# A change to a kernel

A Trainium2 kernel in raw Bass. Each change is traced through the code before it is run; then its result is given, and at the end why.

## The inputs

From the reference program:

~~~python
kernel_name = 'mk_gnn_preln_d4_gnn_r8_3b8757'
~~~

The reference program's inputs, by name, type and shape:

~~~text
x: float32 [12500, 32]
src: int32 [400000]
dst: int32 [400000]
edge_attr_3: float32 [400000, 3]
edge_attr_32: float32 [400000, 32]
edge_attr_5: float32 [400000, 5]
edge_weight1: float32 [400000, 1]
L1_gnn_Wq: float32 [32, 32]
L1_gnn_Wk: float32 [32, 32]
L1_gnn_Wv: float32 [32, 32]
L1_gnn_Wo: float32 [32, 32]
L2_gnn_W: float32 [32, 32]
L3_gnn_W: float32 [6, 8, 8]
~~~

## The kernel

This version passes the check below. Parts that the changes do not touch are left out, as marked.

~~~python
from contextlib import ExitStack
import math
import numpy as np
import concourse.bass as bass
from concourse import mybir
F32 = mybir.dt.float32
I32 = mybir.dt.int32
I16 = mybir.dt.int16
BF16 = mybir.dt.bfloat16
F32R = mybir.dt.float32r
ALU = mybir.AluOpType
ACT = mybir.ActivationFunctionType
AX_X = mybir.AxisListType.X
P = 128
D = 32
G = 4
J = 25
CH = D * J
RING = 5
# ... lines 20 to 22 left out
BIG = 1.0e30
# ... lines 24 to 30 left out
START = 1
HALF = CH // 2
M_COL, Z_COL = D, D + D // 2
LAYER3_TERMS = [(0, 0), (0, 1)] + [(c, i) for c in (1, 2, 3) for i in (2, 3, 4)] + [(c, 5) for c in range(4, 9)]
def gnn_kernel(nc, x_in, src_c, src_pe, dst_c, dst_w, pattern_c, sh_c, wq, wk, wv, wo, w2, w3,
               c_ones, c_tri, c_group, c_iota, c_half, c_sel, c_expand, c_coupling, c_target, out):
    KT = x_in.shape[1]
    NCH = src_c.shape[0]
    TURNS = NCH // RING
    PIECES = KT // PT
    N_PAD = KT * P
    GE = NCH * CH
    E = G * GE
    PC = PT * D
    H1 = KT // H0
    KEYS = PE_MAX * (NCH + 2)
    assert NCH % RING == 0 and KT % PT == 0 and all(sum(PE_COLS[l]) % b[l] == 0 for l in range(LAYERS) for b in (TILE_BUFS, BIT_BUFS))
    assert all(len(set(PE_COLS[l])) == 1 and PE_COLS[l][0] % TILE_BUFS[l] == 0 for l in range(LAYERS))
    h_table = nc.dram_tensor("h_table", [N_PAD, D], F32, kind="Internal").ap()
# ... lines 50 to 55 stand in the diff
    sums_chunks = sums.rearrange("(c p j) f -> c p (j f)", p=P, j=J)
    attn_chunks = attn.rearrange("(c p j) f -> c p (j f)", p=P, j=J)
    with ExitStack() as ctx:
        def sb(name, shape, dt=F32):
            return ctx.enter_context(nc.sbuf_tensor(name, shape, dt))
        def sem(name):
            return ctx.enter_context(nc.semaphore(name))
        def sems(name, n=RING):
            return [sem(f"{name}{r}") for r in range(n)]
        xs = sb("xs", [P, KT, D])
        end_row = sb("end_row", [P, KT], I32)
        begin_row = sb("begin_row", [P, KT], I32)
        part_mask = sb("part_mask", [P, 4, KT])
        part_mean = sb("part_mean", [P, 4, KT])
        counts = sb("counts", [P, KT])
        border = sb("border", [P, 3, 2 * D])
        ln = sb("ln", [P, 4, PT])
        aw = sb("aw", [P, 6, PT])
        idx = sb("idx", [P, RING, J], I32)
        first_idx = sb("first_idx", [G, 1], I32)
        first_q = sb("first_q", [G, D])
# ... lines 77 to 82 stand in the diff
        keys = sb("keys", [P, RING, PE_MAX * P], I16)
        h0_of = sb("h0_of", [P, KEYS], I16)
        h0_mask = sb("h0_mask", [P, PE_MAX, H0])
        tile_rows = sb("tile_rows", [P, H0 * D])
        target = sb("target", [P, H1, 2], I16)
        one_hots = [sb(f"one_hot{b}", [P, H1, P], F32R) for b in range(max(TILE_BUFS))]
        bit_hots = [sb(f"bit_hot{b}", [P, H1, P], BF16)[:, :, :] for b in range(2)]
        work = sb("work", [P, 14, CH])
        (hT, qT, keep, qh, prod, u, d, Z, ph, O, mz_m, mz, nb, s_sb) = (work[:, k, :] for k in range(14))
        one_hot_lo = work[:, 5:7, :].rearrange("p a c -> p (a c)").bitcast(BF16).rearrange("p (j n) -> p j n", n=P)
        one_hot_hi = work[:, 7:9, :].rearrange("p a c -> p (a c)").bitcast(BF16)[:, 0:J * KT]\
            .rearrange("p (j n) -> p j n", n=KT)
# ... lines 95 to 101 stand in the diff
        weighted = [qT, qh, prod]
        bit_hots.append(nb[:, 0:H1 * P // 2].bitcast(BF16).rearrange("p (h n) -> p h n", n=P))
        spare = work[:, 13, 6 * PC - 3 * CH:CH]
        dst_t = spare[:, 0:RING * J].bitcast(I32).rearrange("p (r j) -> p r j", j=J)
        dst_parts = spare[:, RING * J:RING * J + 2 * J].bitcast(I32).rearrange("p (a j) -> p a j", j=J)
        dst_pairs = spare[:, RING * J + 2 * J:RING * J + 4 * J].bitcast(I16).rearrange("p (a j b) -> p a j b", j=J, b=2)
        part_bias = hT[:, 0:4 * KT].rearrange("p (a k) -> p a k", k=KT)
        ones, tri = mx[:, 0:P], mx[:, P:2 * P]
        group_ones = sb("group_ones", [P, P])
        iota = sb("iota", [P, P], I16)
        half = sb("half", [P, 3])
        sel = sb("sel", [P, SH, P], BF16)
# ... lines 114 to 122 left out
        eps = sb("eps", [P, 1])
# ... lines 124 to 131 left out
        early = work[:, 2:10, :].rearrange("p a c -> p (a c)")[:, 0:6 * KEYS].rearrange("p (a k) -> p a k", a=3)
        src_i, src_f = [early[:, k, :].bitcast(I32) for k in (0, 1)], [early[:, k, :] for k in (2, 1)]
        key_i16 = stage(P, -(-KEYS // 2)).bitcast(I16)[:, 0:KEYS]
        bd_q = sb("bd_q", [P, P])
        bd_vo = sb("bd_vo", [P, P])
        bd_w2 = sb("bd_w2", [P, P])
        bd_t = sb("bd_t", [P, SH, P])
        banks = [ctx.enter_context(nc.psum_tensor(f"bank{b}", [P, 512], F32)) for b in range(6)]
        bcast = banks[0:3]
        tile_banks = banks[3:6] + banks[0:2]
        node_ps = banks[5]
        acc = ctx.enter_context(nc.psum_tensor("acc", [P, 2, 512], F32))
        consts_loaded, weights_loaded, x_loaded = sem("consts_loaded"), sem("weights_loaded"), sem("x_loaded")
        zeros_ready, q_zeroed = sem("zeros_ready"), sem("q_zeroed")
        idx_loaded, dwin_loaded, edge_loaded = sems("idx_loaded"), sems("dwin_loaded"), sems("edge_loaded")
        dst_loaded = sems("dst_loaded")
        rows_gathered = [sems(f"rows_gathered{a}_") for a in range(2)]
# ... lines 149 to 157 stand in the diff
        shT_ready = sem("shT_ready")
        bcast_ready, weighted_ready, weighted_used = sems("bcast_ready", 3), sems("weighted_ready", 3), sems("weighted_used", 3)
        msg_copied = sem("msg_copied")
        mask_made = sem("mask_made")
        step = sem("step")
        h_ready, h_stored = sem("h_ready"), sems("h_stored", 2)
        q_ready, q_stored, q_scattered = sem("q_ready"), sem("q_stored"), sem("q_scattered")
        first_loaded, first_gathered, first_stored = sem("first_loaded"), sem("first_gathered"), sem("first_stored")
        node_index_ready, node_gathered = sem("node_index_ready"), sems("node_gathered", PIECES)
        border_loaded = sem("border_loaded")
        prep_lhs, prep_ps = sem("prep_lhs"), sem("prep_ps")
        var_ready, std_ready = sem("var_ready"), sem("std_ready")
        part_in, part_exp = sem("part_in"), sem("part_exp")
        mix_in, mix_ps, mix_out = sem("mix_in"), sem("mix_ps"), sem("mix_out")
        x_ready, x_stored = sem("x_ready"), sem("x_stored")
        block = ctx.enter_context(nc.Block())
        def use(l, t, more=0):
            return t + (l * TURNS + 1 + more)
# ... lines 176 to 193 left out
        def chunk_no(l, t, r, more=0):
            return t * RING + (l * NCH + r + 1 + more)
        @block.sync
        def _(sp):
# ... lines 198 to 208 left out
            sp.wait_ge(zeros_ready, 1)
            for g in range(G):
# ... lines 211 to 218 left out
                store_h(q)
            sp.wait_ge(keys_ready, 1)
            sp.dma_start(key_rows.rearrange("c k -> (c k)").rearrange("(p n) -> p n", p=P), key_i16).then_inc(keys_stored, 16)
            def load_keys(l, t, chunk):
                n = PE_COLS[l][chunk % RING] * P
                c = bass.ds(chunk if t is None else t * RING + chunk, 1)
                sp.dma_start(keys[:, chunk % RING, 0:n], key_rows[c, PE_MAX * P - n:PE_MAX * P].broadcast_to([P, n]))\
                    .then_inc(keys_loaded[chunk % RING], 16)
            for l in range(LAYERS):
                if l == 0:
# ... lines 229 to 234 stand in the diff
                    for r in range(RING):
# ... lines 236 to 245 stand in the diff
                            sp.dma_start(dst_t[:, r, :], dst_c[c].rearrange("o p j -> (o p) j")).then_inc(dst_loaded[r], 16)
                        if l == 1:
                            sp.wait_ge(first_stored, 16)
                            sp.wait_ge(edge_used[r], t + START)
                            sp.dma_start(edge_in[:, r, :], q_chunks[c].rearrange("o p c -> (o p) c")).then_inc(edge_loaded[r], 16)
                        if l == 3:
                            sp.wait_ge(edge_used[r], t + (TURNS + START))
                            sp.dma_start(edge_in[:, r, 0:J * SH], sh_c[c].rearrange("o p c -> (o p) c")).then_inc(edge_loaded[r], 16)
                        sp.wait_ge(one_hot_made, tile_no(one_hot_base, l, t, first_tile(l, max(r - 2, 0)) + START))
                        load_keys(l, t, r + 2)
                if l == 3:
                    sp.wait_ge(edge_used[0], 2 * TURNS + START)
                    sp.dma_start(edge_in[:, 0, 0:J * SH], sh_c[NCH]).then_inc(edge_loaded[0], 16)
                for r in range(RING):
                    sp.wait_ge(outs_stored[r], 16 * (l + 1) * TURNS + START)
                if l == 1:
                    last = attn_chunks[NCH - 1:NCH, D - 1:3 * D:D, (J - 1) * 2 * D:J * 2 * D]
                    sp.dma_start(border[:, :, :], last.broadcast_to([P, 3, 2 * D])).then_inc(border_loaded, 16)
                else:
                    last = sums_chunks[NCH - 1:NCH, D - 1:3 * D:D, (J - 1) * D:J * D]
                    sp.dma_start(border[:, :, 0:D], last.broadcast_to([P, 3, D])).then_inc(border_loaded, 16)
# ... lines 267 to 278 left out
        def _(pool):
            for l in range(LAYERS):
                if l == 1:
                    pool.wait_ge(q_zeroed, 16 * TURNS)
                    for q in range(PIECES):
                        pool.wait_ge(q_ready, q + 1)
                        for k in range(q * PT, (q + 1) * PT):
                            nc.gpsimd.indirect_dma_start(
                                out=q_edges[:, :], out_offset=bass.IndirectOffsetOnAxis(ap=begin_row[:, k:k + 1], axis=0),
# ... lines 288 to 290 left out
                    nc.gpsimd.indirect_dma_start(
                        out=first_q[:, :], out_offset=None, in_=q_table[:, :],
                        in_offset=bass.IndirectOffsetOnAxis(ap=first_idx[:, :], axis=0)).then_inc(first_gathered, 16)
# ... lines 294 to 298 left out
                with pool.Fori(0, TURNS) as t:
                    for r in range(RING):
                        pool.wait_ge(rows_used[r], use(l, t, START - 1))
                        pool.wait_ge(idx_loaded[r], use(l, t) * 16)
                        pool.sem_inc(chunk_begun, 1)
                        for j in range(J - PE_COLS[l][r]):
                            nc.gpsimd.indirect_dma_start(
                                out=rows[:, r, j * D:(j + 1) * D], out_offset=None, in_=h_table[:, :],
                                in_offset=bass.IndirectOffsetOnAxis(ap=idx[:, r, j:j + 1], axis=0)).then_inc(rows_gathered[l % 2][r], 16)
                if l == 0:
                    pool.wait_ge(node_index_ready, 1)
                for r in range(RING):
                    pool.wait_ge(outs_stored[r], 16 * (l + 1) * TURNS + START)
                table, width = (attn, 2 * D) if l == 1 else (sums, D)
                for k in range(KT):
                    nc.gpsimd.indirect_dma_start(
                        out=node_rows[:, k * width:(k + 1) * width], out_offset=None, in_=table[:, :],
# ... lines 316 to 322 stand in the diff
                nc.scalar.activation(ln[:, 2, :], ln[:, 1, :], ACT.Sqrt, bias=eps[:, :], scale=1.0 / D).then_inc(std_ready, 1)
            def mix_copy(n, scale):
                act.wait_ge(mix_ps, n + 1)
                nc.scalar.activation(nT[:, 1, :], node_ps[:, 0:PC], ACT.Copy, scale=scale).then_inc(mix_out, 1)
            def store(l, t, r, chunks, width):
                act.wait_ge(outs_ready[r], use(l, t))
                act.dma_start(chunks[bass.ds(t * RING + r, 1)].rearrange("o p c -> (o p) c"),
                              outs[:, r, 0:width]).then_inc(outs_stored[r], 16)
            def cast_one_hot(l, t, i):
                act.wait_ge(one_hot_made, tile_no(one_hot_base, l, t, i + 1 + START))
                nc.scalar.activation(one_hots[i % TILE_BUFS[l]][:, :, :], bit_hots[i % BIT_BUFS[l]], ACT.Copy).then_inc(one_hot_cast, 1)
            def cast_first(l):
                for i in range(PE_COLS[l][0] + TILE_BUFS[l]):
                    cast_one_hot(l, None, i)
            def cast_next(l, t, r, which):
                for i in tiles(l, r + 1, which):
                    cast_one_hot(l, t, i + TILE_BUFS[l])
            for q in range(PIECES):
                std(q)
            act.wait_ge(zeros_ready, 1)
            cast_first(0)
            with act.Fori(0, TURNS) as t:
# ... lines 345 to 350 stand in the diff
                std(PIECES + q)
                mix_copy(q, float(D) ** -0.5)
            cast_first(1)
# ... lines 354 to 361 stand in the diff
                    act.wait_ge(rise_ready, n)
                    nc.scalar.activation(d, rise, ACT.Relu, scale=-1.0).then_inc(p_in, 1)
                    nc.scalar.activation(u, rise, ACT.Relu).then_inc(decay_in, 1)
                    act.wait_ge(p_in, n)
                    nc.scalar.activation(d, d, ACT.Exp, scale=-1.0).then_inc(p_ready, 1)
                    act.wait_ge(decay_in, n)
                    nc.scalar.activation(u, u, ACT.Exp, scale=-1.0).then_inc(decay_ready, 1)
                    nc.scalar.activation(mz_m, mx[:, 1:CH + 1], ACT.Copy, scale=half[:, 0:1]).then_inc(mz_m_ready, 1)
                    cast_next(1, t, r, range(2, PE_MAX))
                    store(1, t, r, attn_chunks, 2 * CH)
# ... lines 372 to 377 left out
            with act.Fori(0, TURNS) as t:
                for r in range(RING):
                    cast_next(2, t, r, range(PE_MAX))
                    store(2, t, r, sums_chunks, CH)
# ... lines 382 to 385 left out
            with act.Fori(0, TURNS) as t:
                for r in range(RING):
                    cast_next(3, t, r, range(PE_MAX))
                    act.wait_ge(weighted_used[2], t * (6 * RING) + (6 * r + 6 + START))
                    nc.scalar.activation(s_sb.rearrange("p (a c) -> p a c", a=2), acc[:, :, 0:HALF], ACT.Copy).then_inc(msg_copied, 1)
                    store(3, t, r, sums_chunks, CH)
        @block.tensor
        def _(pe):
            for s in weighted_used:
                pe.sem_inc(s, START)
# ... lines 396 to 421 left out
            with pe.Fori(0, NCH) as c:
                gather_next(0, c, range(2))
                pe.wait_ge(one_hot_ready, c + (1 + START))
                pe.wait_ge(counts_added, c + START)
# ... lines 426 to 430 left out
            pe.wait_ge(counts_added, NCH + START)
# ... lines 432 to 439 left out
            with pe.Fori(0, NCH) as c:
                gather_next(1, c, range(PE_COLS[1][0]))
                pe.wait_ge(prod_ready, c + 1)
                pe.wait_ge(score_copied, c + START)
# ... lines 444 to 450 left out
            with pe.Fori(0, NCH) as c:
# ... lines 452 to 454 left out
            def spread(c, n):
                pe.wait_ge(weighted_ready[n % 3], c * 6 + (n // 3 + START))
# ... lines 457 to 461 left out
            def couple(c, n):
                pe.wait_ge(weighted_ready[n % 3], c * 6 + (n // 3 + 1 + START))
                if n == 0:
                    pe.wait_ge(msg_copied, c + START)
# ... lines 466 to 468 left out
            with pe.Fori(0, NCH) as c:
                gather_next(3, c, range(1))
                for n in range(3):
                    spread(c, n)
                gather_next(3, c, range(1, TILE_BUFS[3]))
                for n in range(2 * SH):
                    couple(c, n)
                    if n == SH - 2:
                        gather_next(3, c, range(TILE_BUFS[3], PE_COLS[3][0]))
                    if n + 3 < 2 * SH:
# ... lines 479 to 485 stand in the diff
                steps[0] += 1
                ins.then_inc(step, 1)
                v.wait_ge(step, steps[0])
            def by_edge(ap):
                return ap.rearrange("p (i j) -> p j i", j=J)
            def pairs(ap):
                return ap.rearrange("p a (n b) -> p a n b", b=2)
# ... lines 493 to 500 stand in the diff
            nc.vector.memset(bd_t[:, :, :], 0.0)
            link(nc.vector.memset(counts[:, :], 0.0))
            def layer_norm(n, q):
                x = xs[:, q * PT:(q + 1) * PT, :]
                xc = nt[:, 0, :].rearrange("p (k f) -> p k f", f=D)
                sq = nt[:, 1, :].rearrange("p (k f) -> p k f", f=D)
                link(nc.vector.reduce_sum(ln[:, 0, :], x, axis=AX_X))
                link(nc.vector.tensor_scalar(ln[:, 0, :], ln[:, 0, :], -1.0 / D, None, ALU.mult))
                link(nc.vector.tensor_tensor(xc, x, spread_over(ln[:, 0, :], D), ALU.add))
                link(nc.vector.tensor_tensor(sq, xc, xc, ALU.mult))
# ... lines 511 to 516 left out
                nc.vector.scalar_tensor_tensor(out=h.rearrange("p (k f) -> p k f", f=D), in0=xc, scalar=0.0,
                                               in1=spread_over(ln[:, 3, :], D), op0=ALU.max, op1=ALU.mult).then_inc(h_ready, 1)
# ... lines 519 to 529 left out
            link(nc.vector.tensor_scalar(src_f[1], src_f[0], 1.0 / H0, 0.5 / H0 - 0.5, ALU.mult, ALU.add))
            link(nc.vector.tensor_scalar(src_f[1], src_f[1], 2.0 ** 23 + 2.0 ** 22, None, ALU.add))
            link(nc.vector.tensor_scalar(src_f[1], src_f[1], -(2.0 ** 23 + 2.0 ** 22), None, ALU.add))
            link(nc.vector.scalar_tensor_tensor(out=src_f[0][:, KEYS:2 * KEYS], in0=src_f[1][:, KEYS:2 * KEYS], scalar=-float(H0),
                                                in1=src_f[0][:, KEYS:2 * KEYS], op0=ALU.mult, op1=ALU.add))
# ... lines 535 to 537 left out
            nc.vector.scalar_tensor_tensor(out=key_i16, in0=src_f[1][:, 0:KEYS], scalar=float(P), in1=src_f[0][:, 0:KEYS],
                                           op0=ALU.mult, op1=ALU.add).then_inc(keys_ready, 1)
            def make_one_hot(l, t, i):
# ... lines 541 to 545 left out
                nc.vector.tensor_tensor(pairs(bit_hots[i % BIT_BUFS[l]]),
                                        pairs(keys[:, chunk % RING, q * P:(q + 1) * P].unsqueeze(1)).broadcast_to(by_pair),
                                        target[:, :, :].unsqueeze(2).broadcast_to(by_pair), ALU.is_equal).then_inc(one_hot_made, 1)
            def mask_h0(l, t, chunk):
                n = PE_COLS[l][chunk % RING]
                at = chunk * PE_MAX + PE_MAX - n
                of = h0_of[:, bass.ds(at if t is None else t * (RING * PE_MAX) + at, n)]
                nc.vector.tensor_tensor(h0_mask[:, 0:n, :], of.unsqueeze(2).broadcast_to([P, n, H0]),
                                        iota[:, 0:H0].unsqueeze(1).broadcast_to([P, n, H0]), ALU.is_equal).then_inc(mask_made, 1)
            def pick(l, t, i):
                (chunk, q), b = place(l, i), i % TILE_BUFS[l]
                if q == 0:
                    mask_h0(l, t, chunk)
                    v.wait_ge(mask_made, (t * RING if t is not None else 0) + (l * (NCH + 1) + chunk + 1))
# ... lines 560 to 562 left out
                nc.vector.tensor_tensor(tile_rows[:, :].rearrange("p (h f) -> p h f", f=D),
                                        tile_banks[b][:, 0:H0 * D].rearrange("p (h f) -> p h f", f=D),
                                        spread_over(h0_mask[:, q, :], D), ALU.mult).then_inc(tile_used, 1)
# ... lines 566 to 581 left out
            v.wait_ge(weights_loaded, (5 + G) * 16)
# ... lines 583 to 589 left out
            for n, m in ((0, 0), (1, 2)):
                last = nc.vector.tensor_copy(w_t_wide[:, n, :].rearrange("p (g f) -> p g f", g=G),
                                             w_t[:, m:m + 1, :].broadcast_to([D, G, D]))
            last.then_inc(prep_lhs, 1)
            v.wait_ge(prep_ps, 1)
            for g in range(G):
# ... lines 596 to 599 left out
            seen = set()
            for n, (c, i) in enumerate(LAYER3_TERMS):
                to = t_tmp[:, :] if c in seen else t_sum[:, c, :]
                link(nc.vector.tensor_tensor(to, w3_full[:, i, :], coupling[:, n, :], ALU.mult))
                if c in seen:
                    link(nc.vector.tensor_tensor(t_sum[:, c, :], t_sum[:, c, :], t_tmp[:, :], ALU.add))
                seen.add(c)
            for g in range(G):
                q = slice(D * g, D * g + D)
# ... lines 609 to 620 stand in the diff
                    def then(ins, r=r, at=at, t=t):
# ... lines 622 to 628 stand in the diff
                    then(nc.vector.tensor_copy(dst_pairs[:, :, :, :], dst_parts[:, :, :].unsqueeze(3).broadcast_to([P, 2, J, 2])))
                    for to, of, n in ((one_hot_lo, 0, P), (one_hot_hi, 1, KT)):
                        last = nc.vector.tensor_tensor(pairs(to), dst_pairs[:, of, :, :].unsqueeze(2).broadcast_to([P, J, n // 2, 2]),
                                                       pairs(iota[:, 0:n].unsqueeze(1)).broadcast_to([P, J, n // 2, 2]), ALU.is_equal)
                    last.then_inc(one_hot_ready, 1)
                    pick_next(0, t, r, range(2))
                    wait_rows(0, t, r)
                    v.wait_ge(edge_loaded[r], use(0, t) * 16)
                    nc.vector.tensor_tensor(prod, rows[:, r, :], edge_in[:, r, :], ALU.mult).then_inc(rows_used[r], 1)
                    pick_next(0, t, r, range(2, 3))
# ... lines 639 to 646 stand in the diff
                    pick_next(0, t, r, range(5, PE_MAX))
                    v.wait_ge(counts_ready, chunk_no(0, t, r))
                    v.wait_ge(counts_added, t * RING + (r + START))
                    nc.vector.tensor_tensor(counts[:, :], counts[:, :], acc[:, 0, 0:KT], ALU.add).then_inc(counts_added, 1)
# ... lines 651 to 656 stand in the diff
            link(nc.vector.memset(a, 1.0))
            link(nc.vector.tensor_tensor_scan(e, a, b, 0.0, ALU.mult, ALU.add))
            link(nc.vector.tensor_tensor(e, e, b, ALU.subtract))
            link(nc.vector.tensor_tensor(end, e, acc[:, 0, 0:KT], ALU.add))
            link(nc.vector.tensor_tensor(begin, end, counts[:, :], ALU.subtract))
            link(nc.vector.tensor_scalar(ne, counts[:, :], 0.5, None, ALU.is_ge))
            link(nc.vector.tensor_copy(part_mask[:, 0, :], ne))
            for g in range(3):
                link(nc.vector.tensor_scalar(a, begin, float((g + 1) * GE) - 0.5, None, ALU.is_lt))
                link(nc.vector.tensor_scalar(b, end, float((g + 1) * GE) + 0.5, None, ALU.is_gt))
                link(nc.vector.tensor_tensor(part_mask[:, g + 1, :], a, b, ALU.mult))
            link(nc.vector.tensor_scalar(a, counts[:, :], 1.0, None, ALU.max))
            link(nc.vector.reciprocal(b, a))
            link(nc.vector.tensor_tensor(part_mean[:, :, :], part_mask[:, :, :],
                                         b.unsqueeze(1).broadcast_to([P, 4, KT]), ALU.mult))
            def row_of(edge):
                link(nc.vector.tensor_scalar(grp, edge, float(GE) - 0.5, None, ALU.is_gt))
                for g in range(2, G):
                    link(nc.vector.tensor_scalar(a, edge, float(g * GE) - 0.5, None, ALU.is_gt))
                    link(nc.vector.tensor_tensor(grp, grp, a, ALU.add))
                link(nc.vector.scalar_tensor_tensor(out=edge, in0=grp, scalar=-float(GE), in1=edge, op0=ALU.mult, op1=ALU.add))
                link(nc.vector.tensor_scalar(a, edge, 1.0 / CH, 0.5 / CH - 0.5, ALU.mult, ALU.add))
                link(nc.vector.tensor_scalar(a, a, 2.0 ** 23 + 2.0 ** 22, None, ALU.add))
                link(nc.vector.tensor_scalar(a, a, -(2.0 ** 23 + 2.0 ** 22), None, ALU.add))
                link(nc.vector.scalar_tensor_tensor(out=edge, in0=a, scalar=float((G - 1) * CH), in1=edge, op0=ALU.mult, op1=ALU.add))
                link(nc.vector.scalar_tensor_tensor(out=edge, in0=grp, scalar=float(CH), in1=edge, op0=ALU.mult, op1=ALU.add))
# ... lines 683 to 688 left out
            link(nc.vector.tensor_scalar(no, no, float(P), float(E), ALU.mult, ALU.add))
            link(nc.vector.tensor_scalar(no, no, half[:, 2:3], None, ALU.add))
            link(nc.vector.tensor_tensor(a, begin, no, ALU.subtract))
            link(nc.vector.tensor_tensor(a, a, ne, ALU.mult))
# ... lines 693 to 699 left out
            def parts_sum(rows_of_piece, weights):
                link(nc.vector.tensor_tensor(agg, rows_of_piece, spread_over(weights[:, 0, :], D), ALU.mult))
                for g in range(3):
                    link(nc.vector.tensor_tensor(part, spread_over(weights[:, g + 1, :], D),
                                                 border[:, g:g + 1, 0:D].broadcast_to([P, PT, D]), ALU.mult))
# ... lines 705 to 715 left out
                    v.wait_ge(border_loaded, 16 * (l + 1))
                    v.wait_ge(one_hot_cast, one_hot_base[l + 1])
                v.wait_ge(node_gathered[q], 16 * PT * (l + 1))
                return xs[:, q * PT:(q + 1) * PT, :], slice(q * PT, (q + 1) * PT)
            for q in range(PIECES):
                x, ks = node_start(0, q)
                parts_sum(piece(q), part_mean[:, :, ks])
                add_h(agg, q)
                link(nc.vector.tensor_tensor(x, x, agg, ALU.add))
                layer_norm(PIECES + q, q)
# ... lines 726 to 735 stand in the diff
                    def then(ins, r=r, at=at, t=t):
                        at[0] += 1
# ... lines 738 to 754 stand in the diff
                    then(nc.vector.tensor_tensor(rise, mx[:, 0:CH], nb, ALU.add))
                    nc.vector.tensor_tensor(rise, s_sb, rise, ALU.subtract).then_inc(rise_ready, 1)
                    pick_next(1, t, r, range(2, PE_MAX))
# ... lines 758 to 766 stand in the diff
                    v.wait_ge(outs_stored[r], t * 16 + (1 * TURNS * 16 + START))
                    row = outs[:, r, :].rearrange("p (j f) -> p j f", j=J)
                    then(nc.vector.transpose(row[:, :, 0:D], by_edge(O)))
                    nc.vector.transpose(row[:, :, D:2 * D], by_edge(mz)).then_inc(outs_ready[r], 1)
                    assert at[0] == per_chunk1
            steps[0] += NCH * per_chunk1
            link(nc.vector.tensor_scalar(part_bias, part_mask[:, :, :], BIG, -BIG, ALU.mult, ALU.add))
            for q in range(PIECES):
                x, ks = node_start(1, q)
                at_m, at_z = piece(q, 2 * D, D)[:, :, 0], piece(q, 2 * D, D)[:, :, Z_COL - M_COL]
                w, top, z = aw[:, 0:4, :], aw[:, 4, :], aw[:, 5, :]
                link(nc.vector.tensor_tensor(w[:, 0, :], at_m, part_mask[:, 0, ks], ALU.mult))
                link(nc.vector.tensor_tensor(w[:, 0, :], w[:, 0, :], part_bias[:, 0, ks], ALU.add))
                link(nc.vector.tensor_copy(top, w[:, 0, :]))
                for g in range(3):
                    link(nc.vector.scalar_tensor_tensor(out=w[:, g + 1, :], in0=part_mask[:, g + 1, ks], scalar=border[:, g, M_COL:M_COL + 1],
                                                        in1=part_bias[:, g + 1, ks], op0=ALU.mult, op1=ALU.add))
                    link(nc.vector.tensor_tensor(top, top, w[:, g + 1, :], ALU.max))
                nc.vector.tensor_tensor(w, w, top.unsqueeze(1).broadcast_to([P, 4, PT]), ALU.subtract).then_inc(part_in, 1)
                v.wait_ge(part_exp, q + 1)
                link(nc.vector.tensor_tensor(w, w, part_mask[:, :, ks], ALU.mult))
                link(nc.vector.tensor_tensor(z, w[:, 0, :], at_z, ALU.mult))
                for g in range(3):
                    link(nc.vector.scalar_tensor_tensor(out=z, in0=w[:, g + 1, :], scalar=border[:, g, Z_COL:Z_COL + 1], in1=z,
                                                        op0=ALU.mult, op1=ALU.add))
                link(nc.vector.tensor_scalar(z, z, Z_EPS, None, ALU.add))
                link(nc.vector.reciprocal(top, z))
                link(nc.vector.tensor_tensor(w, w, top.unsqueeze(1).broadcast_to([P, 4, PT]), ALU.mult))
                parts_sum(piece(q, 2 * D), w)
                link(mixed(PIECES + q, nt[:, 0, :], nt[:, 1, :]))
                add_h(part, q)
# ... lines 798 to 812 stand in the diff
                    def then(ins, r=r, at=at, t=t):
# ... lines 814 to 820 stand in the diff
                    v.wait_ge(rows_used[r], use(2, t, START))
                    plain_chunk(2, t, r, hT, then)
                    assert at[0] == per_chunk2
            steps[0] += NCH * per_chunk2
            for q in range(PIECES):
                x, ks = node_start(2, q)
                parts_sum(piece(q), part_mask[:, :, ks])
# ... lines 828 to 834 stand in the diff
                r1 = (r + 1) % RING
                v.wait_ge(edge_loaded[r1], 16 * (2 * TURNS + 1) if t is None else (t + (2 * TURNS + 1 + (r + 1) // RING)) * 16)
                sh_f = edge_in[:, r1, 0:J * SH].rearrange("p (j c) -> p j c", c=SH)
                then(nc.vector.tensor_copy(sh3[:, :, 0:SH], sh_f))
                nc.vector.tensor_tensor(sh_rest, sh_f, sh3[:, :, 0:SH], ALU.subtract).then_inc(edge_used[r1], 1)
                v.wait_ge(edge_used[r1], TURNS + 1 + START if t is None else t + (TURNS + 1 + (r + 1) // RING + START))
                then(nc.vector.tensor_copy(sh3[:, :, SH:2 * SH], sh_rest))
                then(nc.vector.tensor_tensor(sh3[:, :, 2 * SH:3 * SH], sh_rest, sh3[:, :, SH:2 * SH], ALU.subtract))
                if t is not None:
                    v.wait_ge(bcast_ready[2], t * (6 * RING) + 6 * (r + 1))
                nc.vector.transpose(by_edge(shT), sh_parts).then_inc(shT_ready, 1)
            split_sh(None, -1, link)
# ... lines 847 to 853 stand in the diff
                    def then(ins, r=r, at=at, t=t):
                        at[0] += 1
                        ins.then_inc(step, 1)
# ... lines 857 to 863 stand in the diff
                        v.wait_ge(bcast_ready[n % 3], uses + 1)
                        v.wait_ge(weighted_used[n % 3], uses + START)
                        nc.vector.tensor_tensor(weighted[n % 3][:, 0:HALF], bcast[n % 3][:, 0:HALF],
                                                hT[:, (n % 2) * HALF:(n % 2 + 1) * HALF], ALU.mult).then_inc(weighted_ready[n % 3], 1)
                        if n in pick_after[(r + 1) % RING]:
                            pick_next(3, t, r, [pick_after[(r + 1) % RING].index(n)])
                    split_sh(t, r, then)
                    v.wait_ge(msg_copied, chunk_no(0, t, r, START))
                    plain_chunk(3, t, r, s_sb, then)
                    assert at[0] == per_chunk3
            steps[0] += NCH * per_chunk3
# ... lines 875 to 913 left out
def constants(KT):
# ... lines 915 to 936 left out
    return {
# ... lines 938 to 940 left out
        "c_iota": np.broadcast_to(p.astype(np.int16), (P, P)).copy(),
# ... lines 942 to 947 left out
_INS = ("x_in", "src_c", "src_pe", "dst_c", "dst_w", "pattern_c", "sh_c", "wq", "wk", "wv", "wo", "w2", "w3",
        "c_ones", "c_tri", "c_group", "c_iota", "c_half", "c_sel", "c_expand", "c_coupling", "c_target")
def laid_out(a):
    n, e = a["x"].shape[0], a["src"].shape[0]
    KT = -(-n // (P * PT)) * PT
    NCH = e // (G * CH)
    assert NCH * G * CH == e and NCH % RING == 0
    def by_chunk(edges):
        return edges.reshape(G, NCH, D, J, -1).transpose(1, 0, 2, 3, 4).reshape(NCH, P, -1)
    dst = a["dst"]
    before = np.concatenate([np.full(1, -1, dst.dtype), dst[:-1]]).reshape(G, NCH, CH)[:, :, :1]
    windows = np.concatenate([before, dst.reshape(G, NCH, CH)], axis=2).transpose(1, 0, 2)
# ... lines 960 to 962 left out
    pe_cols = np.concatenate([src_c, src_c, src_c])[0:NCH + 2, :, J - PE_MAX:J]
    src_pe = np.concatenate([pe_cols.transpose(0, 2, 1).reshape(P, -1), pe_cols.transpose(1, 0, 2).reshape(P, -1)], axis=1)
    x = np.concatenate([a["x"], np.zeros((KT * P - n, D), a["x"].dtype)])
    laid = {
        "x_in": x.reshape(KT, P, D).transpose(1, 0, 2),
        "src_c": src_c, "src_pe": src_pe, "dst_c": by_chunk(dst), "dst_w": windows,
# ... lines 969 to 973 left out
def kernel(**inputs):
# ... lines 975 to 979 left out
    args = [nc.dram_tensor(name, a.shape, mybir.dt.from_np(a.dtype), kind="ExternalInput").ap() for name, a in arrays.items()]
    args.append(nc.dram_tensor("out", arrays["x_in"].shape, F32, kind="ExternalOutput").ap())
# ... lines 982 to 985 left out
~~~

## The check

Each version is built for the chip and then run in the instruction-level simulator with its race detector on. The run must end, and the outputs must be finite and agree with the reference within bounds. A version can fail by a data race, a semaphore race, a deadlock, NaN or inf, wrong values, a read of memory that it has not written, or a refusal by the build. The simulator fills memory that was never written with NaN and refuses most reads of bytes that still belong to an earlier tile. The race detector takes semaphore waits and drains, with what follows from them, as order. Queue order serves between TensorE's matmuls and transposes, except in the row-tile case below; on another engine it does not order a compute instruction's write after an earlier compute instruction's read, whatever the distance. It also counts as data races, when nothing orders them, two engines on one PSUM bank and 32-partition quadrant, reads included; two matmuls from different row tiles of one tiling mode into one bank and quadrant; and two Pool instructions in which different Q7 cores both read or both write the same 16 partitions, the cores being counted from each operand's start partition. A wait on an engine's compute instruction covers its earlier compute instructions. Most reads of SBUF or PSUM bytes last written under another tensor's name are refused, padding included.

## Change 1, to the kernel above

~~~diff
--- before.py
+++ after.py
@@ -50,6 +50,7 @@
     q_table = nc.dram_tensor("q_table", [N_PAD, D], F32, kind="Internal").ap()
     q_edges = nc.dram_tensor("q_edges", [E + N_PAD, D], F32, kind="Internal").ap()
     key_rows = nc.dram_tensor("key_rows", [NCH + 2, PE_MAX * P], I16, kind="Internal").ap()
+    keep_rows = nc.dram_tensor("keep_rows", [NCH, G, CH], F32, kind="Internal").ap()
     sums = nc.dram_tensor("sums", [E, D], F32, kind="Internal").ap()
     attn = nc.dram_tensor("attn", [E, 2 * D], F32, kind="Internal").ap()
     q_chunks = q_edges[0:E, :].rearrange("(c p j) f -> c p (j f)", p=P, j=J)
@@ -77,6 +78,7 @@
         rows = sb("rows", [P, RING, CH])
         edge_in = sb("edge_in", [P, RING, CH])
         dwin = sb("dwin", [P, RING, CH + 1], I32)
+        keeps = [dwin[:, r, 0:CH].bitcast(F32) for r in range(RING)]
         outs = sb("outs", [P, RING, 2 * CH])
         node_rows = outs[:, :, :].rearrange("p r c -> p (r c)")
         h_parts = sb("h_parts", [P, 2, KT * D], F32R)
@@ -95,7 +97,6 @@
         node_work = work[:, 10:14, :].rearrange("p a c -> p (a c)")[:, 0:6 * PC].rearrange("p (a c) -> p a c", c=PC)
         h_new, nT, nt = node_work[:, 0:2, :], node_work[:, 2:4, :], node_work[:, 4:6, :]
         mx = sb("mx", [P, CH + 1])
-        carry = sb("carry", [P, 4])
         sh_parts, shT = u[:, 0:CH // 2].bitcast(BF16), u[:, CH // 2:CH].bitcast(BF16)
         sh_rest = d[:, 0:J * SH].rearrange("p (j c) -> p j c", c=SH)
         rise = qT
@@ -149,9 +150,10 @@
         chunk_begun = sem("chunk_begun")
         parts_ready, keys_ready, keys_stored, keys_loaded = sem("parts_ready"), sem("keys_ready"), sem("keys_stored"), sems("keys_loaded")
         one_hot_made, one_hot_cast, tile_ready, tile_used, picked = sem("one_hot_made"), sem("one_hot_cast"), sem("tile_ready"), sem("tile_used"), sem("picked")
-        rows_used, edge_used, keep_ready = sems("rows_used"), sems("edge_used"), sems("keep_ready")
+        rows_used, edge_used, keep_used = sems("rows_used"), sems("edge_used"), sems("keep_used")
         outs_ready, outs_stored = sems("outs_ready"), sems("outs_stored")
         one_hot_ready, counts_ready, counts_added = sem("one_hot_ready"), sem("counts_ready"), sem("counts_added")
+        keep_made, keep_stored = sem("keep_made"), sem("keep_stored")
         prod_ready, score_ready, score_copied, nb_ready = sem("prod_ready"), sem("score_ready"), sem("score_copied"), sem("nb_ready")
         decay_in, decay_ready, p_in, p_ready = sem("decay_in"), sem("decay_ready"), sem("p_in"), sem("p_ready")
         mx_ready, rise_ready, mz_m_ready = sem("mx_ready"), sem("rise_ready"), sem("mz_m_ready")
@@ -229,6 +231,8 @@
                     sp.wait_ge(keys_stored, 16)
                 else:
                     sp.wait_ge(one_hot_made, one_hot_base[l] + START)
+                if l == 1:
+                    sp.wait_ge(keep_stored, 16 * NCH + START)
                 load_keys(l, None, 0)
                 load_keys(l, None, 1)
                 with sp.Fori(0, TURNS) as t:
@@ -236,10 +240,16 @@
                         c = bass.ds(t * RING + r, 1)
                         sp.wait_ge(rows_used[r], use(l, t, START - 1))
                         sp.dma_start(idx[:, r, :], src_c[c].rearrange("o p j -> (o p) j")).then_inc(idx_loaded[r], 16)
-                        sp.wait_ge(keep_ready[r], use(l, t, START - 1))
-                        for g in range(G):
-                            sp.dma_start(dwin[D * g:D * g + D, r, :],
-                                         dst_w[c, g, :].broadcast_to([D, CH + 1])).then_inc(dwin_loaded[r], 16)
+                        if l == 0:
+                            sp.wait_ge(keep_made, t * RING + (r + 1))
+                            for g in range(G):
+                                sp.dma_start(dwin[D * g:D * g + D, r, :],
+                                             dst_w[c, g, :].broadcast_to([D, CH + 1])).then_inc(dwin_loaded[r], 16)
+                        else:
+                            sp.wait_ge(keep_used[r], use(l - 1, t, START - 1))
+                            for g in range(G):
+                                sp.dma_start(keeps[r][D * g:D * g + D, :],
+                                             keep_rows[c, g, :].broadcast_to([D, CH])).then_inc(dwin_loaded[r], 16)
                         if l == 0:
                             sp.dma_start(edge_in[:, r, :], pattern_c[c].rearrange("o p c -> (o p) c")).then_inc(edge_loaded[r], 16)
                             sp.wait_ge(one_hot_ready, t * RING + START)
@@ -316,7 +326,7 @@
                         in_offset=bass.IndirectOffsetOnAxis(ap=end_row[:, k:k + 1], axis=0)).then_inc(node_gathered[k // PT], 16)
         @block.scalar
         def _(act):
-            for s in (*outs_stored, score_copied, msg_copied):
+            for s in (*outs_stored, score_copied, msg_copied, keep_stored):
                 act.sem_inc(s, START)
             def std(n):
                 act.wait_ge(var_ready, n + 1)
@@ -345,6 +355,9 @@
                 act.dma_start(q_edges[bass.ds(t * (RING * P * J), RING * P * J), :].rearrange("(p r a) f -> p r (a f)", p=P, r=RING),
                               qT.unsqueeze(1).broadcast_to([P, RING, CH])).then_inc(q_zeroed, 16)
                 for r in range(RING):
+                    act.wait_ge(keep_made, t * RING + (r + 1 + RING))
+                    act.dma_start(keep_rows[bass.ds(t * RING + r, 1)].rearrange("o g c -> (o g) c"),
+                                  keep[0:P:D, :]).then_inc(keep_stored, 16)
                     cast_next(0, t, r, range(PE_MAX))
                     store(0, t, r, sums_chunks, CH)
             for q in range(PIECES):
@@ -354,8 +367,8 @@
             with act.Fori(0, TURNS) as t:
                 for r in range(RING):
                     n = chunk_no(0, t, r)
-                    act.wait_ge(keep_ready[r], use(1, t, START))
-                    nc.scalar.activation(nb, keep, ACT.Copy, scale=BIG, bias=-BIG).then_inc(nb_ready, 1)
+                    act.wait_ge(dwin_loaded[r], use(1, t) * (16 * G))
+                    nc.scalar.activation(nb, keeps[r], ACT.Copy, scale=BIG, bias=-BIG).then_inc(nb_ready, 1)
                     act.wait_ge(score_ready, n)
                     nc.scalar.activation(s_sb.rearrange("p (a c) -> p a c", a=2), acc[:, :, 0:HALF], ACT.Copy).then_inc(score_copied, 1)
                     cast_next(1, t, r, range(2))
@@ -479,7 +492,8 @@
                         spread(c, n + 3)
         @block.vector
         def _(v):
-            for s in (*rows_used, *keep_ready, *edge_used, *weighted_ready, one_hot_ready, one_hot_made, counts_added):
+            v.sem_inc(keep_made, RING)
+            for s in (*rows_used, *keep_used, *edge_used, *weighted_ready, one_hot_ready, one_hot_made, counts_added):
                 v.sem_inc(s, START)
             steps = [0]
             def link(ins):
@@ -493,8 +507,7 @@
             def spread_over(ap, n):
                 return ap.unsqueeze(2).broadcast_to([P, ap.shape[1], n])
             nc.vector.memset(bd_w2[:, :], 0.0)
-            link(nc.vector.memset(qT, 0.0))
-            nc.vector.memset(carry[:, :], 0.0).then_inc(zeros_ready, 1)
+            nc.vector.memset(qT, 0.0).then_inc(zeros_ready, 1)
             nc.vector.memset(eps[:, :], LN_EPS)
             nc.vector.memset(bd_q[:, :], 0.0)
             nc.vector.memset(bd_vo[:, :], 0.0)
@@ -609,12 +622,16 @@
                 last = nc.vector.tensor_copy(bd_t[q, :, q], t_sum[q, :, :])
             link(last)
             nc.vector.memset(aw[:, :, :], 0.0).then_inc(prep_lhs, 1)
-            def start_chunk(l, t, r):
-                v.wait_ge(dwin_loaded[r], use(l, t) * (16 * G))
-                nc.vector.tensor_tensor(keep, dwin[:, r, 1:CH + 1], dwin[:, r, 0:CH], ALU.is_equal).then_inc(keep_ready[r], 1)
+            def last_of(ap):
+                return ap[:, CH - 1:CH]
+            def make_keep(t, r):
+                v.wait_ge(dwin_loaded[r], use(0, t) * (16 * G))
+                v.wait_ge(keep_stored, t * (16 * RING) + (16 * r + START))
+                nc.vector.tensor_tensor(keep, dwin[:, r, 1:CH + 1], dwin[:, r, 0:CH], ALU.is_equal).then_inc(keep_made, 1)
+            link(nc.vector.memset(last_of(O), 0.0))
             pick_first(0)
             steps0 = steps[0]
-            per_chunk = 5
+            per_chunk = 4
             with v.Fori(0, TURNS) as t:
                 for r in range(RING):
                     at = [0]
@@ -622,7 +639,7 @@
                         at[0] += 1
                         ins.then_inc(step, 1)
                         v.wait_ge(step, t * (RING * per_chunk) + (steps0 + r * per_chunk + at[0]))
-                    start_chunk(0, t, r)
+                    make_keep(t, r)
                     v.wait_ge(dst_loaded[r], use(0, t) * 16)
                     nc.vector.tensor_scalar(dst_parts[:, 0, :], dst_t[:, r, :], P - 1, None, ALU.bitwise_and)
                     then(nc.vector.tensor_scalar(dst_parts[:, 1, :], dst_t[:, r, :], P.bit_length() - 1, None, ALU.logical_shift_right))
@@ -639,8 +656,7 @@
                     v.wait_ge(rows_used[r], use(0, t, START))
                     then(nc.vector.transpose(by_edge(hT), prod))
                     pick_next(0, t, r, range(3, 4))
-                    then(nc.vector.tensor_tensor_scan(O, keep, hT, carry[:, 3:4], ALU.mult, ALU.add))
-                    then(nc.vector.tensor_copy(carry[:, 3:4], O[:, CH - 1:CH]))
+                    then(nc.vector.tensor_tensor_scan(O, keep, hT, last_of(O), ALU.mult, ALU.add))
                     pick_next(0, t, r, range(4, 5))
                     v.wait_ge(outs_stored[r], t * 16 + (0 * TURNS * 16 + START))
                     nc.vector.transpose(outs[:, r, 0:CH], by_edge(O)).then_inc(outs_ready[r], 1)
@@ -651,6 +667,7 @@
                     assert at[0] == per_chunk
             steps[0] += NCH * per_chunk
             v.wait_ge(prep_ps, 2)
+            v.wait_ge(keep_stored, 16 * NCH + START)
             A = [work[:, k, 0:KT] for k in (2, 3, 4, 5, 6, 7, 8, 9)]
             end, begin, e, grp, a, b, ne, no = A
             link(nc.vector.tensor_copy(b, acc[:, 1, 0:KT]))
@@ -726,10 +743,11 @@
                 mixed(q, h_new[:, (PIECES + q) % 2, :], node_rows[:, q * PC:(q + 1) * PC]).then_inc(q_ready, 1)
                 v.wait_ge(q_ready, q + 1)
             nc.vector.memset(mx[:, 0:1], -BIG)
-            link(nc.vector.memset(carry[:, :], 0.0))
+            for total in (qh, Z, O):
+                link(nc.vector.memset(last_of(total), 0.0))
             pick_first(1)
             steps1 = steps[0]
-            per_chunk1 = 10
+            per_chunk1 = 8
             with v.Fori(0, TURNS) as t:
                 for r in range(RING):
                     at = [0]
@@ -738,17 +756,17 @@
                         ins.then_inc(step, 1)
                         v.wait_ge(step, t * (RING * per_chunk1) + (steps1 + r * per_chunk1 + at[0]))
                     n = chunk_no(0, t, r)
-                    start_chunk(1, t, r)
                     wait_rows(1, t, r)
                     nc.vector.transpose(by_edge(hT), rows[:, r, :]).then_inc(rows_used[r], 1)
                     v.wait_ge(edge_loaded[r], use(1, t) * 16)
                     nc.vector.transpose(by_edge(qT), edge_in[:, r, :]).then_inc(edge_used[r], 1)
                     v.wait_ge(edge_used[r], t + (1 + START))
-                    then(nc.vector.tensor_tensor_scan(qh, keep, qT, carry[:, 0:1], ALU.mult, ALU.add))
+                    v.wait_ge(dwin_loaded[r], use(1, t) * (16 * G))
+                    then(nc.vector.tensor_tensor_scan(qh, keeps[r], qT, last_of(qh), ALU.mult, ALU.add))
                     nc.vector.tensor_tensor(prod, qh, hT, ALU.mult).then_inc(prod_ready, 1)
-                    then(nc.vector.tensor_copy(carry[:, 0:1], qh[:, CH - 1:CH]))
                     pick_next(1, t, r, range(2))
                     v.wait_ge(nb_ready, n)
+                    v.sem_inc(keep_used[r], 1)
                     v.wait_ge(score_copied, chunk_no(0, t, r, START))
                     nc.vector.tensor_tensor_scan(mx[:, 1:CH + 1], nb, s_sb, mx[:, 0:1], ALU.add, ALU.max).then_inc(mx_ready, 1)
                     v.wait_ge(mx_ready, n)
@@ -758,9 +776,8 @@
                     v.wait_ge(decay_ready, n)
                     v.wait_ge(p_ready, n)
                     then(nc.vector.tensor_tensor(ph, d, hT, ALU.mult))
-                    then(nc.vector.tensor_tensor_scan(Z, u, d, carry[:, 1:2], ALU.mult, ALU.add))
-                    then(nc.vector.tensor_tensor_scan(O, u, ph, carry[:, 2:3], ALU.mult, ALU.add))
-                    then(nc.vector.tensor_copy(carry[:, 1:3], work[:, 7:10:2, CH - 1]))
+                    then(nc.vector.tensor_tensor_scan(Z, u, d, last_of(Z), ALU.mult, ALU.add))
+                    then(nc.vector.tensor_tensor_scan(O, u, ph, last_of(O), ALU.mult, ALU.add))
                     v.wait_ge(mz_m_ready, n)
                     then(nc.vector.tensor_copy(mx[:, 0:1], mx[:, CH:CH + 1]))
                     then(nc.vector.scalar_tensor_tensor(out=mz, in0=Z, scalar=half[:, 1:2], in1=mz_m, op0=ALU.mult, op1=ALU.add))
@@ -798,15 +815,16 @@
                 link(nc.vector.tensor_tensor(x, x, agg, ALU.add))
                 layer_norm(2 * PIECES + q, q)
             def plain_chunk(l, t, r, messages, then):
-                then(nc.vector.tensor_tensor_scan(O, keep, messages, carry[:, 3:4], ALU.mult, ALU.add))
-                then(nc.vector.tensor_copy(carry[:, 3:4], O[:, CH - 1:CH]))
+                v.wait_ge(dwin_loaded[r], use(l, t) * (16 * G))
+                then(nc.vector.tensor_tensor_scan(O, keeps[r], messages, last_of(O), ALU.mult, ALU.add))
+                v.sem_inc(keep_used[r], 1)
                 v.wait_ge(outs_stored[r], t * 16 + (l * TURNS * 16 + START))
                 nc.vector.transpose(outs[:, r, 0:CH], by_edge(O)).then_inc(outs_ready[r], 1)
                 v.wait_ge(outs_ready[r], use(l, t))
-            link(nc.vector.memset(carry[:, :], 0.0))
+            link(nc.vector.memset(last_of(O), 0.0))
             pick_first(2)
             steps2 = steps[0]
-            per_chunk2 = 2
+            per_chunk2 = 1
             with v.Fori(0, TURNS) as t:
                 for r in range(RING):
                     at = [0]
@@ -814,7 +832,6 @@
                         at[0] += 1
                         ins.then_inc(step, 1)
                         v.wait_ge(step, t * (RING * per_chunk2) + (steps2 + r * per_chunk2 + at[0]))
-                    start_chunk(2, t, r)
                     pick_next(2, t, r, range(PE_MAX))
                     wait_rows(2, t, r)
                     nc.vector.transpose(by_edge(hT), rows[:, r, :]).then_inc(rows_used[r], 1)
@@ -828,7 +845,7 @@
                 link(mixed(2 * PIECES + q, nt[:, 0, :], nt[:, 1, :]))
                 link(nc.vector.tensor_tensor(x, x, part, ALU.add))
                 layer_norm(3 * PIECES + q, q)
-            link(nc.vector.memset(carry[:, :], 0.0))
+            link(nc.vector.memset(last_of(O), 0.0))
             sh3 = sh_parts.rearrange("p (j c) -> p j c", c=D)
             link(nc.vector.memset(sh_parts, 0.0))
             def split_sh(t, r, then):
@@ -847,7 +864,7 @@
             pick_first(3)
             pick_after = [[(2 * SH * (k + 1)) // (n + 1) for k in range(n)] for n in PE_COLS[3]]
             steps3 = steps[0]
-            per_chunk3 = 5
+            per_chunk3 = 4
             with v.Fori(0, TURNS) as t:
                 for r in range(RING):
                     at = [0]
@@ -857,7 +874,6 @@
                         v.wait_ge(step, t * (RING * per_chunk3) + (steps3 + r * per_chunk3 + at[0]))
                     wait_rows(3, t, r)
                     nc.vector.transpose(by_edge(hT), rows[:, r, :]).then_inc(rows_used[r], 1)
-                    start_chunk(3, t, r)
                     v.wait_ge(rows_used[r], use(3, t, START))
                     for n in range(2 * SH):
                         uses = t * (6 * RING) + (6 * r + n // 3)
~~~

### Trace

1. Hunks in order.
 - New DRAM tensor `keep_rows` [NCH, G, CH] F32.
 - `keeps[r]` is `dwin[:, r, 0:CH]` bitcast to F32.
 - `carry` is dropped.
 - `keep_ready` gives way to `keep_used` (5), `keep_made` and `keep_stored`.
 - SP waits for `keep_stored` at layer 1; layer 0 loads `dst_w`, later layers load `keep_rows` into the same bytes.
 - Act seeds `keep_stored`, stores four rows of `keep` per layer 0 chunk, and reads `keeps[r]` for `nb`.
 - Vector seeds `keep_made` with 5. `start_chunk` becomes `make_keep` in layer 0 only. Scans start from the last column of their own output. Step counts become 4, 8, 1 and 4.

2. Step counts.
 - Layer 0 has two `then` calls for `dst_parts`/`dst_pairs`, one transpose and one scan: 4.
 - Layer 1 loses two carry copies: 10 to 8.
 - Layer 2 has the scan alone: 1.
 - Layer 3 has three in `split_sh` plus one scan: 4.
 - The asserts and the step waits agree with these.

3. Layer 0 refill of `dwin`. SP waits `keep_made >= t*RING + (r+1)`. Let n be the chunk number.
 - n=0..4 need 1..5, given by the seed of 5.
 - n=5 needs 6, which is 5 plus chunk 0's `make_keep`, the last reader of slot 0.
 - n=NCH-1 needs NCH, meaning chunk NCH-6 is made, again the same slot.
 - Correct for every trip.

4. Single buffer `keep`, written by Vector and read by the Act-issued DMA. Act waits `keep_made >= n+1+5`, exactly chunk n's write. `make_keep` for chunk n waits `keep_stored >= 16n+1`.
 - n=0 needs the seed only; n=1 needs 17; n=7 (t=1, r=2) needs 80+32+1=113, which is seven whole stores.
 - Only one store is in flight, so partial increments from two DMAs cannot mix. The DMA page's warning about shared semaphores does not bite.
 - The previous scan that read `keep` was closed by `then`. The new `keep` is read by the scan only after several `then` waits on later Vector instructions, which cover it.

5. Can layer 0 deadlock through Act?
 - Act at chunk n needs `make_keep` n, which opens Vector's chunk n. Vector reaches it after finishing chunk n-1, whose picks concern tiles of chunk n.
 - Act's `cast_next` in chunk n-1 casts those tiles plus `TILE_BUFS`, before `store` n-1, and so before the new wait.
 - Vector's `make_keep` n needs store n-1, issued at the head of Act's chunk n-1. Act reaches that after `outs_ready` of chunk n-2.
 - No edge returns. The body of `pick_next` is left out, but `cast_next` and `cast_first` show the range of casts.

6. After layer 0, `end` is `work[:, 2]`, the bytes of `keep`. Vector waits `keep_stored >= 16*NCH + START` before the `A` computations, so the last DMA has read its source. SP has the same wait before its first `keep_rows` read. That gives complete DRAM writes, and transitively every `make_keep` read of `dwin` is over before `keeps` overwrites it.

7. Layout of `keep_rows`.
 - `keep[0:P:D, :]` takes partitions 0, 32, 64 and 96 through dim 0, [4, 800], into a [4, 800] destination.
 - All 32 partitions of a group held the same window, so broadcasting row g back to 32 partitions restores `keep`.
 - The four loads reach all 128 partitions and columns 0..799. Column 800 is no longer read. The tensor name remains `dwin`.

8. `keep_used` and `dwin_loaded` in layers 1 to 3.
 - Layer 1 t=0 waits `keep_used >= 1`, the seed; t=1 needs 2, after slot r's first use. Layer 2 t=0 needs TURNS+1, all of layer 1. Layer 3 t=0 needs 2*TURNS+1.
 - `v.sem_inc(keep_used[r], 1)` is done by the sequencer, which by the Trainium skill's page "PSUM — Partial Sum Buffer" does not wait for running engine work. Is a reader still active? In layer 1 the `qh` scan was waited for by `then`, and Act's read by `nb_ready`. In `plain_chunk` the scan is inside `then`. Both readers have completed.
 - `dwin_loaded` reaches 64 per use, and the next group of four is issued only after both waiters have passed.

9. Act's `nb` write lost the wait on `keep_ready[r]`, and SP may prefetch `keeps` five chunks ahead. Can Act overwrite `nb` while Vector reads it?
 - Within the loop Act has passed `rise_ready` n, and `store(1, t, r, ...)` waits `outs_ready[r]` of chunk n, which follows both Vector reads of `nb`.
 - The first chunk is harder: `nb` is `work[:, 12]`, inside `node_work`, where `nT` and `nt` are used in the node phase.
 - Act first runs `cast_first(1)`, waiting on `one_hot_made` for layer 1 tiles. Vector makes them after the node loop, with `v.wait_ge(q_ready, q + 1)` in front of `pick_first(1)`. The body of `pick_first` is left out, but SP loads layer 1 keys only once layer 0's count is full, and Act's expected count starts past it. A wait on those instructions covers Vector's earlier node reads.

10. Other waits that went with removed blocks.
 - The carry copy after `prod` also waited for `prod`. Its next hazard is the next chunk's `hT` transpose, and many `then` calls precede that.
 - `rise` overwrites `qT` after the scan's `then`.
 - `hT` is ready for `prod`, because the `edge_used` wait and the scan's `then` come later than its transpose.
 - `edge_in` refills rest on `rows_used` and `edge_used`, not on the old semaphore.
 - `zeros_ready` now sits on the `qT` memset itself, as its readers need.

11. Initial values taken from the output's last column.
 - Layer 0: O is slot 9, zeroed with `link`; `one_hot_lo` and `one_hot_hi` use slots 5 to 8, so column 799 of O survives.
 - Layer 1: `qh`, `Z` and `O` (slots 3, 7, 9) are zeroed after node work, and only their own scans write them in the printed lines.
 - Layers 2 and 3 zero O again; `sh_parts`, `sh_rest` and `weighted` use slots 1, 3, 4, 5 and 6.
 - Each scan is waited for before the next reads its total. The transposes of O are waited for by `outs_ready` or a later `then`. Within a scan the [P, 1] initial is needed at element 0 and column 799 is written last. `stage` is left out, so its overlap with O's last column is not settled by the print.

12. Weighing. No race, cycle or wrong index is established. The riskiest new access is Act's first `nb` write over `node_work`, closed by `cast_first(1)` waiting on `one_hot_made`; next is the scan seeded from its own output, closed by `then` and the memsets. The forecast is a pass.

Verdict before the run: it passes the check (chance of passing: 86 in 100).

### Result

The version passed the check. It also gave the right result on a Trainium2 chip.

## Why change 1 passed

A near version failed with a data race:

~~~text
RaceCondition: Single-core race (core 0)
WRITE(work) without proper synchronization with prior op READ(work) that updates keep_stored to 2001, but this WRITE only waited on keep_stored >= 1985. The prior op is SDMA packets on HWDGE queue of Activation (qActDynamicHW) engines 0,1,2,3 (#273 on engine 0).
[cut]
~~~

From that version to this one:

~~~diff
--- before.py
+++ after.py
@@ -668,4 +668,5 @@
             steps[0] += NCH * per_chunk
             v.wait_ge(prep_ps, 2)
+            v.wait_ge(keep_stored, 16 * NCH + START)
             A = [work[:, k, 0:KT] for k in (2, 3, 4, 5, 6, 7, 8, 9)]
             end, begin, e, grp, a, b, ne, no = A
~~~

In layer 0, `keep` is read by a DMA that Act issues, from `keep[0:P:D, :]`. Each `make_keep` waits only for the stores before its own chunk, so the last one waits for `16*(NCH-1) + START`. After the loop the node work reuses the bytes: `end` is `work[:, 2, 0:KT]`, the slot of `keep`. The added `v.wait_ge(keep_stored, 16 * NCH + START)` covers the last store.

The near version lacks only that line. Its message gives 2001 = 16·125 + 1 as needed and 1985 = 16·124 + 1 as waited, so NCH is 125 and the open read is the last chunk's store. The Activation queue and engines 0 to 3 fit the four-row source. The message names only `work`; the write is likely `tensor_tensor(end, e, acc[:, 0, 0:KT], ALU.add)`, the first printed write to slot 2 after the loop.

The deciding rule is in the Trainium skill's DMA page: only the full completion count shows that the transfer is done. The message agrees. Inside the loop, the wait in `make_keep` keeps one store in flight, so the count stays exact. This version was right on the chip; the near version on a chip is not run.

The trace in hindsight. The forecast was right, and step 6 decided it: it saw that `end` lies on `keep` and named the wait. Step 12 ranks the first `nb` write as riskiest, while the near version broke at the step 6 place. The recounts hold: 4, 8, 1 and 4 step counts, 113 for n=7, TURNS+1 and 2*TURNS+1 for `keep_used`.

Step 5 leaned on the unprinted `pick_next`, step 9 on `pick_first` and the one-hot counts, step 11 on `stage`. The pass settles for the simulator that these bring no deadlock, race or spoiled total.

To carry over. When a DMA becomes a new reader of a reused scratch slot, check the first write to those bytes after the loop, under any alias: where the loop's own wait covers every store but the last, as here, and nothing else orders that write after the last store, a wait for the full completion count there closes it.
